# A change to a kernel

A Trainium2 kernel in raw Bass. Each change is traced through the code before it is run; then its result is given, and at the end why.

## The inputs

From the reference program:

~~~python
kernel_name = 'mk_gps_d1_gnn_r8_e2eb9b'
~~~

The reference program's inputs, by name, type and shape:

~~~text
x: float32 [6250, 256]
src: int32 [106250]
dst: int32 [106250]
edge_attr_64: float32 [106250, 64]
L0_gnn_u: float32 [64, 128]
L0_gnn_W1: float32 [448, 512]
L0_gnn_b1: float32 [512]
L0_gnn_W2: float32 [512, 256]
L0_gnn_b2: float32 [256]
L0_mix_Wq: float32 [4, 256, 256]
L0_mix_Wk: float32 [4, 256, 256]
L0_mix_Wv: float32 [4, 256, 256]
L0_mix_Wo: float32 [4, 256, 256]
L0_mix_bo: float32 [4, 256]
L0_mix_ln1_g: float32 [4, 256]
L0_mix_ln1_b: float32 [4, 256]
L0_mix_W1: float32 [4, 256, 1024]
L0_mix_b1: float32 [4, 1024]
L0_mix_W2: float32 [4, 1024, 256]
L0_mix_b2: float32 [4, 256]
L0_mix_ln2_g: float32 [4, 256]
L0_mix_ln2_b: float32 [4, 256]
L0_ffn_router_w: float32 [32, 256]
L0_ffn_router_b: float32 [32]
L0_ffn_W1: float32 [32, 256, 64]
L0_ffn_b1: float32 [32, 64]
L0_ffn_W2: float32 [32, 64, 256]
L0_ffn_b2: float32 [32, 256]
~~~

## The kernel

This version passes the check below. Parts that the changes do not touch are left out, as marked.

~~~python
from contextlib import ExitStack
import concourse.bass as bass
from concourse import mybir
F32 = mybir.dt.float32
F32R = mybir.dt.float32r
I32 = mybir.dt.int32
U32 = mybir.dt.uint32
ALU = mybir.AluOpType
ACT = mybir.ActivationFunctionType
AX = mybir.AxisListType.X
P = 125
TILES = 50
D = 256
KC = D // 128
PAIR = 2
GROUPS = TILES // PAIR
GT = PAIR * P
N = P * TILES
# ... lines 19 to 23 left out
EA = 64
EDGES = 106250
ECOL = EDGES // P
ROW = EA + 1
SEG = 512
SEGR = SEG // 128
ETILES = -(-EDGES // SEG)
ESEGS = ETILES + TILES - 1
CH = 17
CHUNKS = ECOL // CH
GH = 512
GHC = GH // 128
GLOB = 128
EXP = 32
# ... lines 38 to 43 stand in the diff
RND = 8388608.0
ROWS_LN = LAYERS * KC
NROW = 4 * ROWS_LN + LAYERS * FC + GHC + 1
NCONST = 9 + 128 // DH
SCALE = DH ** -0.25
SORT_DVE = 13
SPARE = ETILES * SEG - EDGES
SPARE_P = SPARE // 2
def build(nc, x, src, edge_attr, u, gW1, gb1, gW2, gb2, Wq, Wk, Wv, Wo, bo, ln1_g, ln1_b, mW1, mb1, mW2, mb2,
          ln2_g, ln2_b, rw, rb, fW1, fb1, fW2, fb2, out):
    edges_sorted = nc.dram_tensor("edges_sorted", (ETILES * SEG, ROW), F32, kind="Internal").ap()
    tokens_sorted = nc.dram_tensor("tokens_sorted", (N, YROW), F32, kind="Internal").ap()
    x_rows = x.rearrange("(p t) d -> p t d", t=TILES)
    edge_rows = edge_attr.rearrange("(p c) a -> p c a", c=ECOL)
    ctx = ExitStack()
    with ctx:
        def sb(name, shape, dt=F32, where=None):
            return (where or ctx).enter_context(nc.sbuf_tensor(name, shape, dt))
        def both(name, shape, where=None):
            return [sb(f"{name}_{n}", shape, F32R, where) for n in ("hi", "lo")]
        bank = [ctx.enter_context(nc.psum_tensor(f"bank{i}", [128, 512], F32)) for i in range(8)]
        PT, PQ, PQT, PM, PH0, PH1, PY, PS = bank
        PH = [PH0, PH1]
        res = sb("res", [P, TILES, YROW])
        ident = sb("ident", [128, 128])
        ones = sb("ones", [128, 128])
# ... lines 70 to 88 left out
        base = sb("base", [P, TILES])
        kcol = sb("kcol", [TILES, 4])
        cmp = sb("cmp", [TILES, ESEGS])
        stage = sb("stage", [P, 2, CH, ROW])
# ... lines 93 to 114 left out
        k_place = ExitStack()
        ksb = sb("ksb", [P, TILES, D], F32, k_place)
        k_place.close()
        pos_f = stage[:, 0, :, :].rearrange("p c r -> p (c r)")[:, 0:ECOL]
        tile_of = stage[:, 1, :, :].rearrange("p c r -> p (c r)")[:, 0:ECOL]
        k_place = ExitStack()
# ... lines 121 to 123 left out
        k_place.close()
        k_place = ExitStack()
        gn = sb("gn", [128, KC, D], F32, k_place)
        ct = sb("ct", [128, KC, 128], F32, k_place)
        mmat = both("mmat", [128, KC, D], k_place)
        mprod = sb("mprod", [128, KC, D], F32, k_place)
        qd = sb("qd", [P, PAIR, D], F32, k_place)
        qn = sb("qn", [P, PAIR, D], F32, k_place)
        qstat = sb("qstat", [P, 3, PAIR * HEADS], F32, k_place)
        qT = both("qT", [128, KC, GT], k_place)
        hid = [sb(f"hid{i}", [128, 2, GT], F32, k_place) for i in range(2)]
        hidh = [both(f"hidh{i}", [128, 2, GT], k_place) for i in range(2)]
        kmask = [sb(f"kmask{i}", [P, ECOL], F32, k_place) for i in range(2)]
# ... lines 137 to 174 stand in the diff
        fpos_i = sb("fpos_i", [P, TILES], I32)
        fexp = sb("fexp", [P, TILES])
# ... lines 177 to 183 stand in the diff
        hsT = sb("hsT", [EH + 1, P])
        orow = [sb(f"orow{i}", [P, D]) for i in range(3)]
        omiss = sb("omiss", [P, 1])
        oidx = [sb(f"oidx{i}", [P, 1], I32) for i in range(3)]
        def sems(names):
            return [ctx.enter_context(nc.semaphore(n)) for n in names.split()]
        src_loaded, x_loaded, rows_loaded, w_qk, w_vo, w_1, w_2 = sems("src_loaded x_loaded rows_loaded w_qk w_vo w_1 w_2")
        w_bias, gw_raw, rw_raw, f_w, attr0, attr1 = sems("w_bias gw_raw rw_raw f_w attr0 attr1")
        consts, cols_T, cols_ready, lcol_ready, e_conv = sems("consts cols_T cols_ready lcol_ready e_conv")
        r_zero, r_cnt, r_m, r_scan, r_mul, r_acc, sort_pe = sems("r_zero r_cnt r_m r_scan r_mul r_acc sort_pe")
        e_mask, e_rank, e_mul, e_acc = sems("e_mask e_rank e_mul e_acc")
        sort_dve, r_table, pos_ready, f_posi = sems("sort_dve r_table pos_ready f_posi")
        key_staged, scattered0, scattered1, spare_rows, spare_written = sems("key_staged scattered0 scattered1 spare_rows spare_written")
        ln_st, ln_step, ln_stats = sems("ln_st ln_step ln_stats")
        qk_hi, qk_lo, w1_hi, w1_lo, w2_hi, w2_lo, gw_hi = sems("qk_hi qk_lo w1_hi w1_lo w2_hi w2_lo gw_hi")
        gw_lo, = sems("gw_lo")
        xs_norm, h_xh, h_T, h_aff, h_hi, h_lo = sems("xs_norm h_xh h_T h_aff h_hi h_lo")
        a_K, a_ks, a_max, c_mbc = sems("a_K a_ks a_max c_mbc")
        g_dk, g_ek, g_xh, g_esum, g_pe = sems("g_dk g_ek g_xh g_esum g_pe")
        ctx_pe, ctx_dve, d_hi, d_lo = sems("ctx_pe ctx_dve d_hi d_lo")
        b_Q, b_soft, b_qe, b_qT, b_qhi, b_qlo, b_M = sems("b_Q b_soft b_qe b_qT b_qhi b_qlo b_M")
        b_x1, = sems("b_x1")
        b_H, b_gelu, b_hhi, b_hlo, b_Y, b_x2 = sems("b_H b_gelu b_hhi b_hlo b_Y b_x2")
        s_in0, s_in1, s_in2, s_in3, s_kb, s_oh, s_hi = sems("s_in0 s_in1 s_in2 s_in3 s_kb s_oh s_hi")
        s_lo, s_pe, s_add, s_ones = sems("s_lo s_pe s_add s_ones")
# ... lines 209 to 219 stand in the diff
            (lh, ll), (rh, rl) = left, right
            mm(o, lh, rh, start, False)
            mm(o, lh, rl, False, False)
            return mm(o, ll, rh, False, stop)
        def counted(eng, value):
            if isinstance(value, int):
                return value
            register = eng.alloc_register()
            eng.reg_mov(register, value)
            return register
        def at(halves, *where):
            return [h[where] for h in halves]
        def pipeline(eng, depth, body):
            for i in range(depth):
                body(i, lambda d, i=i: d <= i)
            with eng.Fori(depth, GROUPS) as i:
# ... lines 236 to 241 stand in the diff
        def h_attn(l, g):
            return l * (3 * GROUPS) + (g + GROUPS)
        def h_mlp(l, g):
            return l * (3 * GROUPS) + (g + 2 * GROUPS)
        def chunks(b, k=KC, n=GT):
            return b[:, 0:k * n].rearrange("p (k n) -> p k n", k=k)
# ... lines 248 to 251 left out
        block = ctx.enter_context(nc.Block())
        @block.sync
        def _(sp):
# ... lines 255 to 259 left out
            sp.dma_start(colrows[r:r + GHC, :], gb1.rearrange("(c f) -> c f", f=128)).then_inc(rows_loaded, 16)
            sp.dma_start(colrows[r + GHC:r + GHC + 1, :], u[0:1, :]).then_inc(rows_loaded, 16)
# ... lines 262 to 282 left out
            sp.wait_ge(b_x2, 2 * LAYERS * GROUPS)
            sp.wait_ge(ln_stats, LN_LAST)
            sp.dma_start(raw_g1[:, 0:2, :], gW1[0:D, :].rearrange("(k p) n -> p k n", p=128)).then_inc(gw_raw, 16)
            sp.dma_start(raw_g1[0:EA, 2, :], gW1[D:D + EA, :]).then_inc(gw_raw, 16)
            sp.dma_start(raw_gu[:, :], gW1[D + EA:D + EA + GLOB, :]).then_inc(gw_raw, 16)
            sp.dma_start(raw_g2[:, :, :], gW2.rearrange("(k p) n -> p k n", p=128)).then_inc(gw_raw, 16)
# ... lines 289 to 294 stand in the diff
            sp.wait_ge(spare_written, 16)
            def load_segment(n, slot):
                first = sp.value_load(efirst_i[0:1, bass.ds(n, 1)], min_val=0, max_val=(ETILES - 1) * SEG)
                if not (isinstance(n, int) and n < 4):
                    sp.wait_ge(s_lo, n - 3)
                    sp.wait_ge(s_kb, n - 3)
                sp.dma_start(rows_in[slot][:, :, :],
                             edges_sorted[bass.ds(first, SEG), :].rearrange("(p r) c -> p r c", r=SEGR)).then_inc(S_IN[slot], 16)
            for n in range(4):
                load_segment(n, n)
            with sp.Fori(1, ESEGS // 4) as q:
# ... lines 306 to 308 left out
            def load_x(g, slot):
                sp.dma_start(x_in[:, slot, :, :], x_rows[:, bass.ds(g * PAIR, PAIR), :]).then_inc(N_IN[slot], 16)
            load_x(0, 0)
            load_x(1, 1)
            with sp.Fori(1, GROUPS // 2) as q:
                for slot in range(2):
                    sp.wait_ge(n_x, 2 * (2 * q + (slot - 1)) - 1)
                    sp.wait_ge(n_xn, 2 * q + (slot - 1))
                    load_x(2 * q + slot, slot)
            sp.wait_ge(n_x, 2 * (GROUPS - 2) - 1)
# ... lines 319 to 345 stand in the diff
            nc.gpsimd.memset(eps[:, :], EPS).then_inc(consts, 1)
            nc.gpsimd.memset(blockmask[:, :], 0.0).then_inc(consts, 1)
            nc.gpsimd.memset(stage[:, 0, :, :], 0.0).then_inc(consts, 1)
            pool.wait_ge(consts, 4)
            nc.gpsimd.affine_select(out=ident[:, :], in_=ones[:, :], compare_op=ALU.is_equal, fill=0.0,
                                    base=0, pattern=[[-1, 128]], channel_multiplier=1).then_inc(consts, 1)
            nc.gpsimd.affine_select(out=tri[:, :], in_=ones[:, :], compare_op=ALU.is_gt, fill=0.0,
# ... lines 353 to 357 left out
            for tile, pattern, mult in ((iota_node, [[TILES, P]], 0), (iota_seg, [[1, ESEGS]], 0), (iota_part, [[1, 1]], 1)):
                nc.gpsimd.iota(tile[:, :], pattern=pattern, base=0, channel_multiplier=mult,
                               allow_small_or_imprecise_dtypes=True).then_inc(consts, 1)
            nc.gpsimd.memset(stage[:, 0, :, EA:ROW], -1.0).then_inc(spare_rows, 1)
            pool.wait_ge(spare_rows, 1)
            pool.dma_start(edges_sorted[EDGES:ETILES * SEG, :].rearrange("(p r) c -> p r c", r=SPARE // SPARE_P),
                           stage[0:SPARE_P, 0, 0:SPARE // SPARE_P, :]).then_inc(spare_written, 16)
            pool.wait_ge(spare_written, 16)
            def load_attr(c, slot):
                pool.dma_start(stage[:, slot, :, 0:EA], edge_rows[:, bass.ds(c * CH, CH), :]).then_inc(ATTR[slot], 16)
            def scatter(q, slot):
                c = 2 * q + slot
                nc.gpsimd.tensor_copy(idx[:, slot, :], pos_i[:, bass.ds(c * CH, CH)]).then_inc(key_staged, 1)
                nc.gpsimd.tensor_copy(stage[:, slot, :, EA], src_f[:, bass.ds(c * CH, CH)]).then_inc(key_staged, 1)
                staged, loaded = counted(pool, 2 * c + 2), counted(pool, 16 * q + 16)
                pool.wait_ge(pos_ready, 1)
                pool.wait_ge(key_staged, staged)
                pool.wait_ge(ATTR[slot], loaded)
                for j in range(CH):
                    nc.gpsimd.indirect_dma_start(
                        out=edges_sorted, out_offset=bass.IndirectOffsetOnAxis(ap=idx[:, slot, j:j + 1], axis=0),
                        in_=stage[:, slot, j, :], in_offset=None).then_inc(SCATTERED[slot], 16)
            nc.gpsimd.memset(pos_f, 0.0).then_inc(e_acc, 1)
            def place(b, slot):
                pool.wait_ge(e_rank, b + 1)
                nc.gpsimd.tensor_tensor(krank[slot][:, :], krank[slot][:, :], kmask[slot][:, :], ALU.mult).then_inc(e_mul, 1)
                pool.wait_ge(e_acc, b + 1)
                pool.wait_ge(e_mul, b + 1)
                nc.gpsimd.tensor_tensor(pos_f, pos_f, krank[slot][:, :], ALU.add).then_inc(e_acc, 1)
# ... lines 387 to 402 left out
            def seg_low(n, slot, turn):
# ... lines 404 to 406 left out
                if not (isinstance(n, int) and n < 2):
                    used = counted(pool, n - 1)
                    pool.wait_ge(spare_written, 16)
                    pool.wait_ge(S_IN[slot], loaded)
                    pool.wait_ge(s_oh, used)
                else:
                    pool.wait_ge(S_IN[slot], loaded)
                nc.gpsimd.tensor_tensor(kb[:, par, :], rows_in[slot][:, :, EA], tile, ALU.subtract).then_inc(s_kb, 1)
# ... lines 415 to 417 left out
                nc.gpsimd.tensor_tensor(ehl[par][:, :, EA + 2:2 * EA + 2], rows_in[slot][:, :, 0:EA],
                                        f32(ehl[par][:, :, 0:EA]), ALU.subtract).then_inc(s_lo, 1)
            for n in range(4):
                seg_low(n, n, 0)
            with pool.Fori(1, ESEGS // 4) as q:
# ... lines 423 to 425 left out
            nc.gpsimd.iota(res[:, :, D + 2], pattern=[[1, TILES]], base=0, channel_multiplier=TILES,
                           allow_small_or_imprecise_dtypes=True).then_inc(f_ones, 1)
            pool.wait_ge(f_ones, 1)
            pool.wait_ge(f_posi, 1)
            for t in range(TILES):
                nc.gpsimd.indirect_dma_start(
                    out=tokens_sorted, out_offset=bass.IndirectOffsetOnAxis(ap=fpos_i[:, t:t + 1], axis=0),
                    in_=res[:, t, :], in_offset=None).then_inc(f_scat, 16)
            def put(n, slot):
                rows, places = counted(pool, n + 1), counted(pool, 2 * n + 2)
                pool.wait_ge(f_scat, 16 * TILES)
                pool.wait_ge(f_row, rows)
                pool.wait_ge(f_idx, places)
# ... lines 439 to 449 stand in the diff
                return nc.scalar.activation(o, i, ACT.Identity, **kw)
            def normalise(o, st, g, done):
                for j in range(PAIR):
                    t = g * PAIR + j
                    a = ident_act(o[:, j, :], res[:, bass.ds(t, 1), 0:D].rearrange("p a d -> p (a d)"),
                                  scale=st[:, bass.ds(t, 1), 0:1].rearrange("p a d -> p (a d)"),
                                  bias=st[:, bass.ds(t, 1), 1:2].rearrange("p a d -> p (a d)"))
                a.then_inc(done, 1)
            def split_hi(o, i, loaded, count, done):
                act.wait_ge(loaded, count)
                nc.scalar.copy(o, i).then_inc(done, 1)
            act.wait_ge(consts, NCONST)
            act.wait_ge(cols_T, 1)
            nc.scalar.copy(cols[:, :], PS[:, 0:NROW]).then_inc(cols_ready, 1)
            act.wait_ge(ln_stats, 1)
            with act.Fori(0, GROUPS) as g:
                for j in range(PAIR):
                    t = g * PAIR + j
                    row = res[:, bass.ds(t, 1), 0:D].rearrange("p a d -> p (a d)")
                    a = ident_act(row, row, scale=xst[:, bass.ds(t, 1), 0:1].rearrange("p a d -> p (a d)"),
                                  bias=xst[:, bass.ds(t, 1), 1:2].rearrange("p a d -> p (a d)"))
                a.then_inc(xs_norm, 1)
            with act.Fori(0, LAYERS) as l:
                act.wait_ge(b_x2, l * (2 * GROUPS))
                split_hi(wqk[0][:, :, :], raw[:, 0:KC * 2 * D].rearrange("p (k n) -> p k n", k=KC), w_qk, 32 * l + 32, qk_hi)
                def affine_of(col, n):
                    act.wait_ge(h_T, n + 1)
                    act.wait_ge(h_lo, n)
                    for k in range(KC):
                        a = ident_act(affine[:, k, :], chunks(PT)[:, k, :], scale=lcol[:, col + k:col + k + 1],
                                      bias=lcol[:, col + KC + k:col + KC + k + 1])
                    a.then_inc(h_aff, 1)
                def h_high(n, read, count):
                    act.wait_ge(h_aff, n + 1)
                    act.wait_ge(read, count)
                    nc.scalar.copy(hT[0][:, :, :], affine[:, :, :]).then_inc(h_hi, 1)
                act.wait_ge(lcol_ready, 4 * l + 4)
                act.wait_ge(ln_stats, 2 * l + 2)
                def keys(i, live):
# ... lines 489 to 494 left out
                    if live(2):
                        n = l * GROUPS + (i - 2)
                        act.wait_ge(a_K, n + 1)
                        nc.scalar.copy(pair(ksb, i - 2), PQ[0:P, :].rearrange("p (j d) -> p j d", j=PAIR)).then_inc(a_ks, 1)
# ... lines 499 to 501 left out
                nc.scalar.copy(mbc[:, :], PS[0:P, 0:D]).then_inc(c_mbc, 1)
                def key_exp(g, slot):
# ... lines 504 to 508 left out
                    nc.scalar.activation(ek[:, slot, :, :], ek[:, slot, :, :], ACT.Exp, scale=SCALE).then_inc(g_ek, 1)
# ... lines 510 to 515 left out
                nc.scalar.copy(mmat[0][:, :, :], mprod[:, :, :]).then_inc(d_hi, 1)
                def attend(i, live):
# ... lines 518 to 520 left out
                    if live(3):
# ... lines 522 to 524 left out
                        nc.scalar.copy(qT[0][:, :, :], chunks(PQT)).then_inc(b_qhi, 1)
                    if live(2):
                        act.wait_ge(b_soft, 5 * (l * GROUPS + (i - 2)) + 2)
                        nc.scalar.activation(qd[:, :, :], qd[:, :, :], ACT.Exp, scale=SCALE).then_inc(b_qe, 1)
# ... lines 529 to 533 left out
                def mlp(i, live):
                    n2 = l * GROUPS + (i - 2)
                    def gelu(c):
# ... lines 537 to 539 left out
                        for j in range(2):
                            a = nc.scalar.activation(hid[c % 2][:, j, :], chunks(PH[c % 2])[:, j, :], ACT.Gelu,
                                                     bias=lcol[:, 4 * KC + 2 * c + j:4 * KC + 2 * c + j + 1])
                        a.then_inc(b_gelu, 1)
                        act.wait_ge(b_gelu, 4 * n2 + c + 1)
                        nc.scalar.copy(hidh[c % 2][0][:, :, :], hid[c % 2][:, :, :]).then_inc(b_hhi, 1)
# ... lines 546 to 561 left out
            nc.scalar.copy(g1[0][:, 0:2, :], raw_g1[:, 0:2, :]).then_inc(gw_hi, 1)
            nc.scalar.copy(g1[0][0:EA, 2, :], raw_g1[0:EA, 2, :]).then_inc(gw_hi, 1)
            nc.scalar.copy(g2[0][:, :, :], raw_g2[:, :, :]).then_inc(gw_hi, 1)
            act.wait_ge(rw_T, 1)
            nc.scalar.copy(rwT[:, :, :], chunks(PT, KC, EXP)).then_inc(rw_ready, 1)
            def seg_hi(n, slot, turn):
                act.wait_ge(S_IN[slot], 16 * turn + 16)
                if not (isinstance(n, int) and n < 2):
                    act.wait_ge(s_pe, n - 1)
                nc.scalar.copy(ehl[slot % 2][:, :, 0:EA], rows_in[slot][:, :, 0:EA]).then_inc(s_hi, 1)
# ... lines 572 to 577 left out
            def graph(i, live):
                if live(2):
                    for c in range(2):
# ... lines 581 to 583 left out
                        for j in range(2):
                            a = nc.scalar.activation(ghid[c][:, j, :], chunks(PH[c])[:, j, :], ACT.Relu,
                                                     bias=g1col[:, 2 * c + j:2 * c + j + 1])
                        a.then_inc(n_relu, 1)
                if live(1):
                    act.wait_ge(n_T, i)
                    act.wait_ge(n_H, 2 * (i - 1))
                    nc.scalar.copy(cT[0][:, 0:2, :], chunks(PT)).then_inc(n_hi, 1)
                    nc.scalar.copy(cT[0][0:EA, 2, :], PS[0:EA, 0:GT]).then_inc(n_hi, 1)
                if live(0):
                    act.wait_ge(n_T, i)
                    for slot in range(2):
                        act.wait_ge(N_IN[slot], 16 * ((i + 2 - slot) // 2))
                    for j in range(PAIR):
                        xin = x_in[:, bass.ds(i % 2, 1), j, :].rearrange("p a d -> p (a d)")
                        t = i * PAIR + j
                        a = ident_act(xn[:, j, :], xin, scale=xst[:, bass.ds(t, 1), 0:1].rearrange("p a d -> p (a d)"),
                                      bias=xst[:, bass.ds(t, 1), 1:2].rearrange("p a d -> p (a d)"))
                    a.then_inc(n_xn, 1)
                if live(2):
                    for c in range(2):
# ... lines 605 to 607 left out
                        nc.scalar.copy(ghh[c][0][:, :, :], ghid[c][:, :, :]).then_inc(n_hhi, 1)
            pipeline(act, 3, graph)
            act.wait_ge(ln_stats, LN_LAST + 1)
            def route(i, live):
                if live(0):
                    act.wait_ge(n_zT, i)
                    for j in range(PAIR):
                        row = res[:, bass.ds(i * PAIR + j, 1), :].rearrange("p a d -> p (a d)")
                        a = ident_act(zt[:, j, :], row[:, 0:D], scale=row[:, D:D + 1], bias=row[:, D + 1:D + 2])
                    a.then_inc(n_z, 1)
                if live(1):
                    act.wait_ge(n_zT, i)
# ... lines 620 to 639 stand in the diff
                for j in range(PAIR):
                    nc.vector.bn_stats(bn[:, bass.ds(t + j, 1), :].rearrange("p a d -> p (a d)"), tiles[j]).then_inc(ln_st, 1)
            def rstd_all(o, seq):
                steps = [0]
                def step(instruction):
                    instruction.then_inc(ln_step, 1)
                    steps[0] += 1
# ... lines 647 to 650 left out
                step(nc.vector.tensor_tensor(two_mean, bn[:, :, 1], bn[:, :, 4], ALU.add))
                step(nc.vector.tensor_tensor(half_diff, bn[:, :, 1], bn[:, :, 4], ALU.subtract))
                step(nc.vector.tensor_tensor(m2, bn[:, :, 2], bn[:, :, 5], ALU.add))
                stepped(2)
                step(nc.vector.tensor_tensor(diff2, half_diff, half_diff, ALU.mult))
                stepped()
                step(nc.vector.scalar_tensor_tensor(out=var_sum, in0=diff2, scalar=D / 4.0, in1=m2, op0=ALU.mult, op1=ALU.add))
                stepped()
                step(nc.vector.tensor_scalar(var, var_sum, 1.0 / D, EPS, ALU.mult, ALU.add))
                stepped()
                step(nc.vector.tensor_scalar(lnt_i[:, :], var.bitcast(I32), 1, None, ALU.logical_shift_right))
# ... lines 662 to 675 left out
                nc.vector.scalar_tensor_tensor(out=o[:, :, 1], in0=two_mean, scalar=-0.5, in1=o[:, :, 0],
                                               op0=ALU.mult, op1=ALU.mult).then_inc(ln_stats, 1)
# ... lines 678 to 682 left out
            def count_kinds(kinds, scrap, nk, width, segs, kind, kind_int, first_int, turn):
# ... lines 684 to 688 left out
                dve.wait_ge(sort_pe, 3 * turn + 1)
                nc.vector.tensor_copy(tot[:, 0:nk], PS[0:P, 64:64 + nk]).then_inc(sort_dve, 1)
                dve.wait_ge(sort_dve, SORT_DVE * turn + 1)
                nc.vector.tensor_tensor_scan(totinc[:, 0:nk], ones[0:P, 0:nk], tot[:, 0:nk], 0.0, ALU.mult, ALU.add).then_inc(sort_dve, 1)
                dve.wait_ge(sort_dve, SORT_DVE * turn + 2)
                nc.vector.tensor_tensor(base[:, 0:nk], totinc[:, 0:nk], tot[:, 0:nk], ALU.subtract).then_inc(sort_dve, 1)
                dve.wait_ge(sort_dve, SORT_DVE * turn + 3)
                nc.vector.tensor_tensor(base[:, 0:nk], base[:, 0:nk], PS[0:P, 0:nk], ALU.add).then_inc(sort_dve, 1)
                nc.vector.tensor_copy(kcol[0:nk, 0:1], PS[0:nk, 128:129]).then_inc(sort_dve, 1)
                dve.wait_ge(sort_dve, SORT_DVE * turn + 4)
                dve.wait_ge(sort_pe, 3 * turn + 2)
                nc.vector.tensor_scalar(kcol[0:nk, 1:2], PS[0:nk, 130:131], 1.0 / width, 0.5 / width - 0.5, ALU.mult, ALU.add).then_inc(sort_dve, 1)
                dve.wait_ge(sort_dve, SORT_DVE * turn + 6)
                nc.vector.tensor_scalar(kcol[0:nk, 2:3], kcol[0:nk, 1:2], RND, None, ALU.add).then_inc(sort_dve, 1)
                dve.wait_ge(sort_dve, SORT_DVE * turn + 7)
                nc.vector.tensor_scalar(kcol[0:nk, 3:4], kcol[0:nk, 2:3], -RND, None, ALU.add).then_inc(sort_dve, 1)
                dve.wait_ge(sort_dve, SORT_DVE * turn + 8)
                nc.vector.tensor_tensor(kcol[0:nk, 1:2], kcol[0:nk, 3:4], iota_part[0:nk, :], ALU.add).then_inc(sort_dve, 1)
                dve.wait_ge(sort_dve, SORT_DVE * turn + 9)
                nc.vector.tensor_scalar(cmp[0:nk, 0:segs], iota_seg[0:nk, 0:segs], kcol[0:nk, 1:2], None, ALU.is_ge).then_inc(sort_dve, 1)
                dve.wait_ge(sort_pe, 3 * turn + 3)
                nc.vector.tensor_scalar(kind[:, 0:segs], PS[:, 0:segs], -1.0, None, ALU.add).then_inc(sort_dve, 1)
                dve.wait_ge(sort_dve, SORT_DVE * turn + 11)
                nc.vector.tensor_copy(kind_int[:, 0:segs], kind[0:1, 0:segs]).then_inc(sort_dve, 1)
                nc.vector.tensor_tensor(segtmp[:, 0:segs], iota_seg[0:1, 0:segs], kind[0:1, 0:segs], ALU.subtract).then_inc(sort_dve, 1)
                dve.wait_ge(sort_dve, SORT_DVE * turn + 12)
                dve.wait_ge(sort_dve, SORT_DVE * turn + 13)
                nc.vector.tensor_scalar(first_int[:, 0:segs], segtmp[:, 0:segs], float(width), None, ALU.mult).then_inc(r_table, 1)
            def place_tokens(kinds, scr, pos, pos_int):
                nc.vector.memset(pos, 0.0).then_inc(r_zero, 1)
                dve.wait_ge(r_zero, 1)
                with dve.Fori(0, EXP) as b:
# ... lines 721 to 723 left out
                    nc.vector.tensor_tensor_scan(scr[1], ones[0:P, 0:TILES], scr[0],
                                                 base[:, bass.ds(b, 1)], ALU.mult, ALU.add).then_inc(r_scan, 1)
                    dve.wait_ge(r_scan, b + 1)
                    nc.vector.tensor_tensor(scr[2], scr[1], scr[0], ALU.mult).then_inc(r_mul, 1)
# ... lines 728 to 922 left out
            for i in range(2):
                nc.vector.memset(f32(ehl[i][:, :, EA:EA + 2]), 1.0).then_inc(s_ones, 1)
            dve.wait_ge(gw_hi, 3)
            nc.vector.tensor_tensor(g1[1][:, 0:2, :], raw_g1[:, 0:2, :], f32(g1[0][:, 0:2, :]), ALU.subtract).then_inc(gw_lo, 1)
            nc.vector.tensor_tensor(g1[1][0:EA, 2, :], raw_g1[0:EA, 2, :], f32(g1[0][0:EA, 2, :]), ALU.subtract).then_inc(gw_lo, 1)
            nc.vector.tensor_tensor(g2[1][:, :, :], raw_g2[:, :, :], f32(g2[0][:, :, :]), ALU.subtract).then_inc(gw_lo, 1)
            dve.wait_ge(gcol_pe, 1)
            nc.vector.tensor_tensor(g1col[:, :], PS[:, 0:2 * GHC:2], cols[:, NROW - 1 - GHC:NROW - 1], ALU.add).then_inc(gcol_ready, 1)
            dve.wait_ge(s_ones, 3)
            def seg_add(n, par):
# ... lines 933 to 936 left out
                nc.vector.tensor_tensor(o, o, [PS, PM][par][0:P, 0:2 * EA + 2], ALU.add).then_inc(s_add, 1)
# ... lines 938 to 957 left out
            def graph(i, live):
# ... lines 959 to 963 left out
                if live(0):
                    for slot in range(2):
                        dve.wait_ge(N_IN[slot], 16 * ((i + 2 - slot) // 2))
# ... lines 967 to 969 left out
                    nc.vector.tensor_scalar(crec[:, 0, :, :], sums[:, :, EA:EA + 1], 1.0, None, ALU.max).then_inc(n_an, 1)
                    nc.vector.tensor_tensor(asum[:, :, :], sums[:, :, 0:EA], sums[:, :, EA + 2:2 * EA + 2], ALU.add).then_inc(n_an, 1)
# ... lines 972 to 975 left out
                    nc.vector.tensor_tensor(an[:, :, :], asum[:, :, :], crec[:, 1, :, :].to_broadcast((P, PAIR, EA)), ALU.mult).then_inc(n_an, 1)
# ... lines 977 to 983 left out
                if live(1):
                    dve.wait_ge(n_hi, 2 * i)
                    nc.vector.tensor_tensor(cT[1][:, 0:2, :], chunks(PT), f32(cT[0][:, 0:2, :]), ALU.subtract).then_inc(n_lo, 1)
                    nc.vector.tensor_tensor(cT[1][0:EA, 2, :], PS[0:EA, 0:GT], f32(cT[0][0:EA, 2, :]), ALU.subtract).then_inc(n_lo, 1)
                if live(2):
                    for c in range(2):
                        dve.wait_ge(n_hhi, 2 * (i - 2) + c + 1)
                        nc.vector.tensor_tensor(ghh[c][1][:, :, :], ghid[c][:, :, :], f32(ghh[c][0][:, :, :]), ALU.subtract).then_inc(n_hlo, 1)
            pipeline(dve, 4, graph)
            rstd_all(res[:, :, D:D + 2], LN_LAST)
            with dve.Fori(0, GROUPS) as g:
                dve.wait_ge(n_log, g + 1)
                dve.wait_ge(n_top, 6 * g)
                nc.vector.tensor_tensor(logit[:, :, :], PM[0:P, 0:PAIR * EXP].rearrange("p (j e) -> p j e", j=PAIR),
                                        rb_b[:, :].unsqueeze(1).to_broadcast((P, PAIR, EXP)), ALU.add).then_inc(n_top, 1)
                biased, found = counted(dve, 6 * g + 1), counted(dve, 6 * g + 3)
                dve.wait_ge(rw_raw, 32)
                dve.wait_ge(n_top, biased)
                for j in range(PAIR):
                    nc.vector.max(best[:, j, :], logit[:, j, :]).then_inc(n_top, 1)
                dve.wait_ge(rw_raw, 32)
                dve.wait_ge(n_top, found)
                for j in range(PAIR):
                    nc.vector.max_index(besti[:, j, :], best[:, j, :], logit[:, j, :]).then_inc(n_top, 1)
                dve.wait_ge(n_top, 6 * g + 5)
                nc.vector.tensor_copy(res[:, bass.ds(g * PAIR, PAIR), D + 3], besti[:, :, 0]).then_inc(n_top, 1)
            dve.wait_ge(n_top, 6 * GROUPS)
            nc.vector.tensor_copy(fexp[:, :], res[:, :, D + 3]).then_inc(e_conv, 1)
            dve.wait_ge(e_conv, 6)
# ... lines 1013 to 1035 stand in the diff
                for j in range(PAIR):
                    for c in range(k):
                        a = nc.tensor.transpose(o[0:128, c, j * n:(j + 1) * n], i[:, j, c * 128:(c + 1) * 128], ident[0:n, 0:n])
                return a
            pe.wait_ge(consts, NCONST)
            pe.wait_ge(rows_loaded, 7 * 16)
            nc.tensor.transpose(PS[:, 0:NROW], colrows[:, :], ident[0:NROW, 0:NROW]).then_inc(cols_T, 1)
            def count_kinds(nk, segs, turn):
                pe.wait_ge(r_cnt, TILES if turn == 0 else TILES + nk)
                pe.wait_ge(cols_ready, 1)
                mm(PS[0:P, 0:nk], tri[0:P, 0:P], cnt[:, 0:nk], True, True)
                mm(PS[0:P, 64:64 + nk], ones[0:P, 0:P], cnt[:, 0:nk], True, True)
                mm(PS[0:nk, 128:130], cnt[:, 0:nk], ones[0:P, 0:2], True, True).then_inc(sort_pe, 1)
                pe.wait_ge(sort_dve, SORT_DVE * turn + 5)
                mm(PS[0:nk, 130:131], tri[0:nk, 0:nk], kcol[0:nk, 0:1], True, True).then_inc(sort_pe, 1)
                pe.wait_ge(sort_dve, SORT_DVE * turn + 10)
                pe.wait_ge(sort_dve, SORT_DVE * turn + 4)
                mm(PS[:, 0:segs], ones[0:nk, :], cmp[0:nk, 0:segs], True, True).then_inc(sort_pe, 1)
            count_kinds(TILES, ESEGS, 0)
            def xhat_T(n):
                pe.wait_ge(h_xh, n + 1)
                pe.wait_ge(h_aff, n)
                transposes(chunks(PT), xh[0], P).then_inc(h_T, 1)
            with pe.Fori(0, LAYERS) as l:
# ... lines 1060 to 1079 left out
                mm(PS[0:P, 0:D], ones[:, 0:P], dg[:, :, :].rearrange("p k n -> p (k n)"), True, True).then_inc(ctx_pe, 1)
# ... lines 1081 to 1199 left out
            def graph(i, live):
# ... lines 1201 to 1220 left out
                if live(3):
                    g = i - 3
                    pe.wait_ge(n_y, g)
                    for c in range(2):
                        pe.wait_ge(n_hlo, 2 * g + c + 1)
                        for m in range(2):
                            for j in range(PAIR):
                                a = mm3(PY[0:P, j * D:(j + 1) * D], at(ghh[c], slice(None), m, slice(j * P, (j + 1) * P)),
# ... lines 1229 to 1231 left out
            def route(i, live):
                if live(0):
                    pe.wait_ge(n_z, i + 1)
                    pe.wait_ge(n_zTs, i)
                    transposes(chunks(PQ), zt, P).then_inc(n_zT, 1)
                if live(1):
                    g = i - 1
                    pe.wait_ge(n_zTs, g + 1)
                    pe.wait_ge(n_top, 6 * g)
                    for j in range(PAIR):
                        for k in range(KC):
                            a = mm(PM[0:P, j * EXP:(j + 1) * EXP], zT[:, k, j * P:(j + 1) * P], rwT[:, k, :], k == 0, k == KC - 1)
                    a.then_inc(n_log, 1)
            pipeline(pe, 1, route)
# ... lines 1246 to 1273 stand in the diff
          "L0_mix_b2", "L0_mix_ln2_g", "L0_mix_ln2_b", "L0_ffn_router_w", "L0_ffn_router_b", "L0_ffn_W1", "L0_ffn_b1",
          "L0_ffn_W2", "L0_ffn_b2"]
def kernel(**inputs):
    import numpy as np
    import concourse.bacc as bacc
    from concourse.bass_utils import run_bass_kernel_spmd
# ... lines 1280 to 1285 left out
    args.append(nc.dram_tensor("nodes_out", (N, D), F32, kind="ExternalOutput").ap())
# ... lines 1287 to 1289 left out
~~~

## The check

Each version is built for the chip and then run in the instruction-level simulator with its race detector on. The run must end, and the outputs must be finite and agree with the reference within bounds. A version can fail by a data race, a semaphore race, a deadlock, NaN or inf, wrong values, a read of memory that it has not written, or a refusal by the build. The simulator fills memory that was never written with NaN and refuses most reads of bytes that still belong to an earlier tile.

## Change 1, to the kernel above

~~~diff
--- before.py
+++ after.py
@@ -38,6 +38,8 @@
 EH = 64
 YROW = D + 4
 FSEGS = TILES + EXP - 1
+YIN = 9
+OUTS = 3
 EPS = 1e-5
 LN_STEPS = 17
 RSQRT_MAGIC = float(0x5f3759df)
@@ -137,38 +139,43 @@
         krank = [sb(f"krank{i}", [P, ECOL], F32, k_place) for i in range(2)]
         k_place.close()
         layers.close()
+        fw1 = sb("fw1", [128, KC, EXP * EH])
+        fw2 = sb("fw2", [EH + 1, EXP * D])
         gnn = ExitStack()
         agg = sb("agg", [P, TILES, 2 * EA + 2], F32, gnn)
         g1 = both("g1", [128, 3, GH], gnn)
         g2 = both("g2", [128, GHC, D], gnn)
-        raw_g1 = sb("raw_g1", [128, 3, GH], F32, gnn)
-        raw_g2 = sb("raw_g2", [128, GHC, D], F32, gnn)
-        raw_gu = sb("raw_gu", [128, GH], F32, gnn)
         g1col = sb("g1col", [128, GHC], F32, gnn)
         gb2_b = sb("gb2_b", [P, D], F32, gnn)
-        rows_in = [sb(f"rows_in{i}", [128, SEGR, ROW], F32, gnn) for i in range(4)]
-        kb = sb("kb", [128, 2, SEGR], F32, gnn)
-        oh = [sb(f"oh{i}", [128, SEGR, P], F32R, gnn) for i in range(2)]
-        ehl = [sb(f"ehl{i}", [128, SEGR, 2 * EA + 2], F32R, gnn) for i in range(2)]
-        x_in = sb("x_in", [P, 2, PAIR, D], F32, gnn)
-        xn = sb("xn", [P, PAIR, D], F32, gnn)
         an = sb("an", [P, PAIR, EA], F32, gnn)
         asum = sb("asum", [P, PAIR, EA], F32, gnn)
         crec = sb("crec", [P, 2, PAIR, 1], F32, gnn)
-        cT = both("cT", [128, 3, GT], gnn)
-        ghid = [sb(f"ghid{i}", [128, 2, GT], F32, gnn) for i in range(2)]
-        ghh = [both(f"ghh{i}", [128, 2, GT], gnn) for i in range(2)]
-        zt = sb("zt", [P, PAIR, D], F32, gnn)
-        zT = sb("zT", [128, KC, GT], F32, gnn)
         rwT = sb("rwT", [128, KC, EXP], F32, gnn)
         rw_in = sb("rw_in", [EXP, D], F32, gnn)
         rb_b = sb("rb_b", [P, EXP], F32, gnn)
         logit = sb("logit", [P, PAIR, EXP], F32, gnn)
         best = sb("best", [P, PAIR, 8], F32, gnn)
         besti = sb("besti", [P, PAIR, 8], U32, gnn)
+        staged = stage[:, :, :, :].rearrange("p s c r -> p (s c r)")
+        x_in = staged[:, 0:2 * PAIR * D].rearrange("p (s j d) -> p s j d", s=2, j=PAIR)
+        xn = staged[:, 2 * PAIR * D:3 * PAIR * D].rearrange("p (j d) -> p j d", j=PAIR)
+        early = ExitStack()
+        raw_g1 = sb("raw_g1", [128, 3, GH], F32, early)
+        raw_g2 = sb("raw_g2", [128, GHC, D], F32, early)
+        raw_gu = sb("raw_gu", [128, GH], F32, early)
+        rows_in = [sb(f"rows_in{i}", [128, SEGR, ROW], F32, early) for i in range(4)]
+        kb = sb("kb", [128, 2, SEGR], F32, early)
+        oh = [sb(f"oh{i}", [128, SEGR, P], F32R, early) for i in range(2)]
+        ehl = [sb(f"ehl{i}", [128, SEGR, 2 * EA + 2], F32R, early) for i in range(2)]
+        early.close()
+        late = ExitStack()
+        cT = both("cT", [128, 3, GT], late)
+        ghid = [sb(f"ghid{i}", [128, 2, GT], F32, late) for i in range(2)]
+        ghh = [both(f"ghh{i}", [128, 2, GT], late) for i in range(2)]
+        zt = sb("zt", [P, PAIR, D], F32, late)
+        zT = sb("zT", [128, KC, GT], F32, late)
+        late.close()
         gnn.close()
-        fw1 = sb("fw1", [128, KC, EXP * EH])
-        fw2 = sb("fw2", [EH + 1, EXP * D])
         fb1_r = sb("fb1_r", [1, EXP * EH])
         fscr = [sb(f"fscr{i}", [P, TILES]) for i in range(3)]
         fpos = sb("fpos", [P, TILES])
@@ -177,7 +184,7 @@
         fkind = sb("fkind", [128, FSEGS])
         fkind_i = sb("fkind_i", [1, FSEGS], I32)
         ffirst_i = sb("ffirst_i", [1, FSEGS], I32)
-        yin = [sb(f"yin{i}", [P, YROW]) for i in range(3)]
+        yin = [sb(f"yin{i}", [P, YROW]) for i in range(YIN)]
         zs = sb("zs", [P, D])
         zsT = sb("zsT", [128, KC, P])
         hs = sb("hs", [P, EH])
@@ -209,11 +216,12 @@
         gcol_pe, gcol_ready, n_in0, n_in1, n_xn, n_an, n_T = sems("gcol_pe gcol_ready n_in0 n_in1 n_xn n_an n_T")
         n_hi, n_lo, n_H, n_relu, n_hhi, n_hlo, n_Y, n_x, n_y = sems("n_hi n_lo n_H n_relu n_hhi n_hlo n_Y n_x n_y")
         n_z, n_zT, n_zTs, n_log, n_top, rw_T, rw_ready = sems("n_z n_zT n_zTs n_log n_top rw_T rw_ready")
-        f_bias, f_ones, f_scat, f_in0, f_in1, f_in2, f_z = sems("f_bias f_ones f_scat f_in0 f_in1 f_in2 f_z")
+        F_IN = [ctx.enter_context(nc.semaphore(f"f_in{i}")) for i in range(YIN)]
+        f_bias, f_ones, f_scat, f_z = sems("f_bias f_ones f_scat f_z")
         f_T, f_zT, f_h, f_hs, f_hT, f_hTs, f_o = sems("f_T f_zT f_h f_hs f_hT f_hTs f_o")
         f_row, f_idx, f_out0, f_out1, f_out2 = sems("f_row f_idx f_out0 f_out1 f_out2")
         ATTR, SCATTERED, S_IN = [attr0, attr1], [scattered0, scattered1], [s_in0, s_in1, s_in2, s_in3]
-        N_IN, F_IN, F_OUT = [n_in0, n_in1], [f_in0, f_in1, f_in2], [f_out0, f_out1, f_out2]
+        N_IN, F_OUT = [n_in0, n_in1], [f_out0, f_out1, f_out2]
         def mm(o, left, right, start, stop):
             return nc.tensor.matmul(o, left, right, start=start, stop=stop, skip_group_check=True)
         def mm3(o, left, right, start, stop):
@@ -236,6 +244,17 @@
                 body(i, lambda d: True)
             for i in range(GROUPS, GROUPS + depth):
                 body(i, lambda d, i=i: i - d < GROUPS)
+        def segments(eng, depth, body):
+            def step(q, r, live):
+                body(live, lambda d: (YIN * q + (r - d), (r - d) % YIN, q if r >= d else q - 1,
+                                      (r - d) % OUTS, YIN // OUTS * q + (r - d) // OUTS))
+            for r in range(YIN):
+                step(0, r, lambda d, r=r: d <= r)
+            with eng.Fori(1, FSEGS // YIN) as q:
+                for r in range(YIN):
+                    step(q, r, lambda d: True)
+            for r in range(depth):
+                step(FSEGS // YIN, r, lambda d, r=r: d > r)
         LN_LAST = 1 + 2 * LAYERS + 1
         def h_keys(l, g):
             return l * (3 * GROUPS) + g
@@ -289,6 +308,11 @@
             sp.dma_start(gb2_b[:, :], gb2.rearrange("(a n) -> a n", a=1).to_broadcast((P, D))).then_inc(gw_raw, 16)
             sp.dma_start(rw_in[:, :], rw).then_inc(rw_raw, 16)
             sp.dma_start(rb_b[:, :], rb.rearrange("(a n) -> a n", a=1).to_broadcast((P, EXP))).then_inc(rw_raw, 16)
+            for k in range(KC):
+                sp.dma_start(fw1[:, k, :].rearrange("p (e h) -> p e h", h=EH),
+                             fW1[:, k * 128:(k + 1) * 128, :].rearrange("e p h -> p e h")).then_inc(f_w, 16)
+            sp.dma_start(fw2[0:EH, :].rearrange("p (e h) -> p e h", h=D), fW2.rearrange("e p h -> p e h")).then_inc(f_w, 16)
+            sp.dma_start(fw2[EH:EH + 1, :], fb2.rearrange("(a e) h -> a (e h)", a=1)).then_inc(f_w, 16)
             sp.wait_ge(r_table, 1)
             for slot in range(2):
                 sp.wait_ge(SCATTERED[slot], 16 * CH * (CHUNKS // 2))
@@ -319,27 +343,22 @@
             sp.wait_ge(n_xn, GROUPS - 2)
             load_x(GROUPS - 1, 0)
             sp.wait_ge(n_top, 6 * GROUPS)
-            for k in range(KC):
-                sp.dma_start(fw1[:, k, :].rearrange("p (e h) -> p e h", h=EH),
-                             fW1[:, k * 128:(k + 1) * 128, :].rearrange("e p h -> p e h")).then_inc(f_w, 16)
-            sp.dma_start(fw2[0:EH, :].rearrange("p (e h) -> p e h", h=D), fW2.rearrange("e p h -> p e h")).then_inc(f_w, 16)
             sp.dma_start(fb1_r[:, :], fb1.rearrange("(a e) h -> a (e h)", a=1)).then_inc(f_w, 16)
-            sp.dma_start(fw2[EH:EH + 1, :], fb2.rearrange("(a e) h -> a (e h)", a=1)).then_inc(f_w, 16)
             sp.wait_ge(f_scat, 16 * TILES)
             sp.wait_ge(r_table, 2)
             def load_tokens(n, slot):
                 first = sp.value_load(ffirst_i[0:1, bass.ds(n, 1)], min_val=0, max_val=N - P)
                 rows = tokens_sorted[bass.ds(first, P), :]
                 if not isinstance(n, int):
-                    used, placed = counted(sp, n - 2), counted(sp, 2 * (n - 2))
+                    used, placed = counted(sp, n - (YIN - 1)), counted(sp, 2 * (n - (YIN - 1)))
                     sp.wait_ge(f_row, used)
                     sp.wait_ge(f_idx, placed)
                 sp.dma_start(yin[slot][:, :], rows).then_inc(F_IN[slot], 16)
-            for n in range(3):
+            for n in range(YIN):
                 load_tokens(n, n)
-            with sp.Fori(1, FSEGS // 3) as q:
-                for slot in range(3):
-                    load_tokens(3 * q + slot, slot)
+            with sp.Fori(1, FSEGS // YIN) as q:
+                for slot in range(YIN):
+                    load_tokens(YIN * q + slot, slot)
         @block.gpsimd
         def _(pool):
             nc.gpsimd.memset(ones[:, :], 1.0).then_inc(consts, 1)
@@ -439,11 +458,11 @@
                 nc.gpsimd.indirect_dma_start(
                     out=out, out_offset=bass.IndirectOffsetOnAxis(ap=oidx[slot][:, :], axis=0),
                     in_=orow[slot][:, :], in_offset=None, bounds_check=N - 1, oob_is_err=False).then_inc(F_OUT[slot], 16)
-            with pool.Fori(0, FSEGS // 3) as q:
-                for slot in range(3):
-                    put(3 * q + slot, slot)
-            for slot in range(3):
-                pool.wait_ge(F_OUT[slot], 16 * (FSEGS // 3))
+            with pool.Fori(0, FSEGS // OUTS) as q:
+                for slot in range(OUTS):
+                    put(OUTS * q + slot, slot)
+            for slot in range(OUTS):
+                pool.wait_ge(F_OUT[slot], 16 * (FSEGS // OUTS))
         @block.scalar
         def _(act):
             def ident_act(o, i, **kw):
@@ -620,20 +639,24 @@
                     act.wait_ge(n_log, i - 1)
                     nc.scalar.copy(zT[:, :, :], chunks(PQ)).then_inc(n_zTs, 1)
             pipeline(act, 1, route)
-            def expert(n, slot, turn):
-                act.wait_ge(F_IN[slot], 16 * turn + 16)
-                act.wait_ge(f_T, n)
-                y = yin[slot]
-                ident_act(zs[:, :], y[:, 0:D], scale=y[:, D:D + 1], bias=y[:, D + 1:D + 2]).then_inc(f_z, 1)
-                act.wait_ge(f_h, n + 1)
-                act.wait_ge(f_hT, n)
-                nc.scalar.activation(hs[:, :], PM[0:P, 0:EH], ACT.Relu).then_inc(f_hs, 1)
-                act.wait_ge(f_hT, n + 1)
-                act.wait_ge(f_o, n)
-                nc.scalar.copy(hsT[0:EH, :], PQT[0:EH, 0:P]).then_inc(f_hTs, 1)
-            with act.Fori(0, FSEGS // 3) as q:
-                for slot in range(3):
-                    expert(3 * q + slot, slot, q)
+            def expert(live, seg):
+                if live(3):
+                    n = seg(3)[0]
+                    act.wait_ge(f_hT, n + 1)
+                    act.wait_ge(f_o, n)
+                    nc.scalar.copy(hsT[0:EH, :], PQT[0:EH, 0:P]).then_inc(f_hTs, 1)
+                if live(2):
+                    n = seg(2)[0]
+                    act.wait_ge(f_h, n + 1)
+                    act.wait_ge(f_hT, n)
+                    nc.scalar.activation(hs[:, :], PM[0:P, 0:EH], ACT.Relu).then_inc(f_hs, 1)
+                if live(0):
+                    n, slot, turn, _, _ = seg(0)
+                    act.wait_ge(F_IN[slot], 16 * turn + 16)
+                    act.wait_ge(f_T, n)
+                    y = yin[slot]
+                    ident_act(zs[:, :], y[:, 0:D], scale=y[:, D:D + 1], bias=y[:, D + 1:D + 2]).then_inc(f_z, 1)
+            segments(act, 3, expert)
         @block.vector
         def _(dve):
             def moments(tiles, t):
@@ -1013,23 +1036,24 @@
             count_kinds(fexp[:, :], fscr[0][:, :], EXP, P, FSEGS, fkind, fkind_i, ffirst_i, 1)
             place_tokens(fexp[:, :], [t[:, :] for t in fscr], fpos[:, :], fpos_i[:, :])
             nc.vector.memset(hsT[EH:EH + 1, :], 1.0).then_inc(f_bias, 1)
-            def expert(n, slot, turn):
-                y = yin[slot]
-                dve.wait_ge(f_T, n + 1)
-                nc.vector.tensor_copy(zsT[:, :, :], chunks(PT, KC, P)).then_inc(f_zT, 1)
-                dve.wait_ge(f_idx, 2 * n)
-                dve.wait_ge(F_IN[slot], 16 * turn + 16)
-                nc.vector.tensor_scalar(omiss[:, :], y[:, D + 3:D + 4], fkind[0:P, bass.ds(n, 1)], float(4 * N),
-                                        ALU.not_equal, ALU.mult).then_inc(f_idx, 1)
-                dve.wait_ge(f_idx, 2 * n + 1)
-                dve.wait_ge(F_OUT[slot], 16 * turn)
-                nc.vector.tensor_tensor(oidx[slot][:, :], omiss[:, :], y[:, D + 2:D + 3], ALU.add).then_inc(f_idx, 1)
-                dve.wait_ge(f_o, n + 1)
-                nc.vector.scalar_tensor_tensor(out=orow[slot][:, :], in0=PY[0:P, 0:D], scalar=0.0, in1=y[:, 0:D],
-                                               op0=ALU.max, op1=ALU.add).then_inc(f_row, 1)
-            with dve.Fori(0, FSEGS // 3) as q:
-                for slot in range(3):
-                    expert(3 * q + slot, slot, q)
+            def expert(live, seg):
+                if live(4):
+                    n, slot, turn, oslot, oturn = seg(4)
+                    y = yin[slot]
+                    dve.wait_ge(f_idx, 2 * n)
+                    dve.wait_ge(F_IN[slot], 16 * turn + 16)
+                    nc.vector.tensor_scalar(omiss[:, :], y[:, D + 3:D + 4], fkind[0:P, bass.ds(n, 1)], float(4 * N),
+                                            ALU.not_equal, ALU.mult).then_inc(f_idx, 1)
+                    dve.wait_ge(f_idx, 2 * n + 1)
+                    dve.wait_ge(F_OUT[oslot], 16 * oturn)
+                    nc.vector.tensor_tensor(oidx[oslot][:, :], omiss[:, :], y[:, D + 2:D + 3], ALU.add).then_inc(f_idx, 1)
+                    dve.wait_ge(f_o, n + 1)
+                    nc.vector.scalar_tensor_tensor(out=orow[oslot][:, :], in0=PY[0:P, 0:D], scalar=0.0, in1=y[:, 0:D],
+                                                   op0=ALU.max, op1=ALU.add).then_inc(f_row, 1)
+                if live(1):
+                    dve.wait_ge(f_T, seg(1)[0] + 1)
+                    nc.vector.tensor_copy(zsT[:, :, :], chunks(PT, KC, P)).then_inc(f_zT, 1)
+            segments(dve, 4, expert)
         @block.tensor
         def _(pe):
             def transposes(o, i, n, k=KC):
@@ -1246,28 +1270,36 @@
             count_kinds(EXP, FSEGS, 1)
             pe.wait_ge(f_w, 16 * 5)
             pe.wait_ge(f_bias, 1)
-            def expert(n, slot):
-                e = pe.value_load(fkind_i[0:1, bass.ds(n, 1)], min_val=0, max_val=EXP - 1)
-                pe.wait_ge(f_z, n + 1)
-                pe.wait_ge(f_zT, n)
-                for k in range(KC):
-                    a = nc.tensor.transpose(PT[:, k * P:(k + 1) * P], zs[:, k * 128:(k + 1) * 128], ident[0:P, 0:P])
-                a.then_inc(f_T, 1)
-                pe.wait_ge(f_zT, n + 1)
-                mm(PM[0:P, 0:EH], ones[0:1, 0:P], fb1_r[0:1, bass.ds(e * EH, EH)], True, False)
-                for k in range(KC):
-                    a = mm(PM[0:P, 0:EH], zsT[:, k, :], fw1[:, k, bass.ds(e * EH, EH)], False, k == KC - 1)
-                a.then_inc(f_h, 1)
-                pe.wait_ge(f_bias, 1)
-                pe.wait_ge(f_hs, n + 1)
-                nc.tensor.transpose(PQT[0:EH, 0:P], hs[:, :], ident[0:P, 0:P]).then_inc(f_hT, 1)
-                pe.wait_ge(f_hTs, n + 1)
-                pe.wait_ge(f_row, n)
-                mm(PY[0:P, 0:D], hsT[:, :], fw2[:, bass.ds(e * D, D)], True, True).then_inc(f_o, 1)
+            def expert(live, seg):
+                if live(4):
+                    n = seg(4)[0]
+                    e = pe.value_load(fkind_i[0:1, bass.ds(n, 1)], min_val=0, max_val=EXP - 1)
+                    pe.wait_ge(f_hTs, n + 1)
+                    pe.wait_ge(f_row, n)
+                    mm(PY[0:P, 0:D], hsT[:, :], fw2[:, bass.ds(e * D, D)], True, True).then_inc(f_o, 1)
+                if live(3):
+                    hidden = counted(pe, seg(3)[0] + 1)
+                    pe.wait_ge(f_bias, 1)
+                    pe.wait_ge(f_hs, hidden)
+                    nc.tensor.transpose(PQT[0:EH, 0:P], hs[:, :], ident[0:P, 0:P]).then_inc(f_hT, 1)
+                if live(2):
+                    n = seg(2)[0]
+                    e = pe.value_load(fkind_i[0:1, bass.ds(n, 1)], min_val=0, max_val=EXP - 1)
+                    pe.wait_ge(f_hs, n)
+                    pe.wait_ge(f_zT, n + 1)
+                    mm(PM[0:P, 0:EH], ones[0:1, 0:P], fb1_r[0:1, bass.ds(e * EH, EH)], True, False)
+                    for k in range(KC):
+                        a = mm(PM[0:P, 0:EH], zsT[:, k, :], fw1[:, k, bass.ds(e * EH, EH)], False, k == KC - 1)
+                    a.then_inc(f_h, 1)
+                if live(1):
+                    n = seg(1)[0]
+                    pe.wait_ge(f_z, n + 1)
+                    pe.wait_ge(f_zT, n)
+                    for k in range(KC):
+                        a = nc.tensor.transpose(PT[:, k * P:(k + 1) * P], zs[:, k * 128:(k + 1) * 128], ident[0:P, 0:P])
+                    a.then_inc(f_T, 1)
             pe.wait_ge(r_table, 2)
-            with pe.Fori(0, FSEGS // 3) as q:
-                for slot in range(3):
-                    expert(3 * q + slot, slot)
+            segments(pe, 4, expert)
     return nc
 INPUTS = ["x", "src", "edge_attr_64", "L0_gnn_u", "L0_gnn_W1", "L0_gnn_b1", "L0_gnn_W2", "L0_gnn_b2", "L0_mix_Wq", "L0_mix_Wk",
           "L0_mix_Wv", "L0_mix_Wo", "L0_mix_bo", "L0_mix_ln1_g", "L0_mix_ln1_b", "L0_mix_W1", "L0_mix_b1", "L0_mix_W2",
~~~

### Trace

1. Hunks in order.
 - New constants: YIN=9, OUTS=3.
 - `fw1` and `fw2` are allocated before `gnn`. `x_in` and `xn` become views of `stage`. `early` (raw weights, `rows_in`, `kb`, `oh`, `ehl`) and `late` (`cT`, `ghid`, `ghh`, `zt`, `zT`) share one address range.
 - `yin` grows to nine buffers and `F_IN` to nine semaphores. A `segments` helper is added.
 - SP loads `fw1`/`fw2` earlier, and `load_tokens` uses lag YIN-1.
 - Pool loops use OUTS.
 - ACT, DVE and PE expert code becomes pipelined over `zs`, `zsT`, `hs`, `hsT`, PT, PM, PQT and PY.

2. `segments` counts. FSEGS = 50+32-1 = 81, and 81/9 = 9 exactly. Prologue r=0..8 has `d <= r`. The loop runs q=1..8. The tail is `step(9, r)` with `d > r`, r=0..3. Stage d=4 handles n=r-4: 0..4 in the prologue, 9q-4..9q+4 in the loop, and 77..80 in the tail. Stage d=0 ends at 80. Each segment occurs once per stage.

3. Slot numbers. For q=1, r=2, d=4: n=7, slot (-2)%9=7, turn 0, oslot (-2)%3=1, oturn 3+(-1)=2. Segment 7 is 3*2+1, so they agree. For tail r=0, d=4: n=77, slot 5, turn 8, oslot 2, oturn 27-2=25, and 3*25+2=77. Pool's `put(OUTS * q + slot, slot)` runs q=0..26 and closes on 16*27, matching.

4. Can the new order deadlock? In steady step r, PE does out(r-4), transpose hs(r-3), hidden(r-2), transpose zs(r-1).
 - PE out needs `f_hTs` r-3, from ACT step r-1, and `f_row` r-4, from DVE step r-1.
 - PE hs transpose needs `f_hs` r-2, from ACT step r-1 (relu of r-3).
 - PE hidden needs `f_hs` r-2 and `f_zT` r-1, both from step r-1.
 - PE zs transpose needs `f_z` r, from ACT step r-1.
 - ACT in step r needs `f_hT` r-2, `f_o` r-3, `f_h` r-1 and `f_T` r, all from PE step r.
 - DVE needs `f_o` r-3 and `f_T` r, also from PE step r.

 PE depends only on step r-1, so there is no cycle. At r=0 PE and DVE do nothing and ACT writes `zs` after `F_IN[0]`>=16. At the tail's r=3 only PE out(80) and DVE out(80) remain.

5. WAR on each single buffer.
 - `zs`: `act.wait_ge(f_T, n)` covers it.
 - `zsT(r-1)` overwrites what hidden(r-2) reads. DVE waits `f_T` r, and PE issues those transposes after hidden. The Trainium skill's TensorE page has MATMULs completing in program order, so the read is over.
 - `hs(n)`: `act.wait_ge(f_hT, n)`. `hsT(n)`: `act.wait_ge(f_o, n)`.
 - PT: PE waits `f_zT` n. PM: `pe.wait_ge(f_hs, n)`. PY: `f_row` n.
 - PQT: the hs transpose for r-3 has no `f_hTs` wait of its own, but live(4) just before it waited `f_hTs` r-3, so the copy of r-4 is complete. For n=0 live(4) is off and there is no earlier expert copy.

 Each bank has one owner at a time.

6. Do nine `yin` slots recycle safely? Load n=9 goes to slot 0 and waits `f_row` >= 1 and `f_idx` >= 2. Segment 0 is then finished on DVE, and ACT's read of `yin[0]` is upstream of `f_o` 1. Load 80 waits `f_row` 72, covering segment 71 in slot 8. The next `F_IN[slot]` increment thus follows both waits on its previous value, which also answers the semaphore-race question. `orow`/`oidx` wait `F_OUT[oslot]` 16*oturn, for example 16 for n=3, the completed write of segment 0.

7. `f_w`: 2 for `fw1`, 1+1 for `fw2`, 1 for `fb1_r`, making 5, against `pe.wait_ge(f_w, 16 * 5)`. Equal.

8. Early `fw1`/`fw2` (16384+32768 = 49152 bytes) land on the layers area. SP has first waited `b_x2` at 2*LAYERS*GROUPS and `ln_stats` LN_LAST. The last `b_x2` follows the PE's last Y product, and ACT's gelu and copies are upstream of that. Nothing in `gnn` overlaps them, because they are allocated before it.

9. Shifted `gnn` buffers. `agg` now begins 49152 bytes in, and `early` roughly 50 KB later, near 99.5 KB. It may cover what was `kmask`/`krank`, which Pool's `place` uses. The raw loads wait only on `b_x2` and `ln_stats` before `r_table`. Does Pool finish `place` before that? The DVE lines that wait on the last `e_acc` and raise `pos_ready` are left out, and so are the layer buffers before `k_place`. This remains an unconfirmed race risk.

10. `early` against `late`. `late` offsets: `cT` 0-6000, `ghid` to 10000, `ghh` to 18000, `zt` to 20048, `zT` to 22048. `early`: `raw_g1` to 6144, `raw_g2` to 10240, `raw_gu` to 12288, `rows_in` to 16448, `kb` to 16480, `oh` to 20480, `ehl` to 24640.
 - The first `late` write is ACT's `cT[0]` at i=1 after `act.wait_ge(n_T, i)`. PE gives n_T after its segment products and `raw_gu` products, having taken in `xn`/`an`.
 - DVE's `an` follows in its queue the `gw_lo` subtractions, the `oh` work and all `seg_add`.
 - Pool's final reads of `rows_in` are behind `s_kb`/`s_lo`, which the consumers of `oh`/`ehl` must take. The exact PE waits are left out.
 - `ghid`, `ghh`, `zt` and `zT` come later still.

 On the printed lines the overlay is ordered.

11. `x_in`/`xn` on `stage`: 2*17*65=2210 floats, of which x_in takes 1024 and xn 512, ending at 1536. SP waited `SCATTERED[slot]` at 16*17*25 for both slots before the segments, and load_x follows. All 50 chunks have left stage. ACT's first `xn` waits `N_IN[0]` 16, which carries that order. Every byte of `x_in` read is loaded under the same view. The name `staged` inside `scatter` is a local assignment and does not clash.

12. Tail buffers now lie on `agg` instead of raw weights. `fb1_r` takes 8192 bytes, and nine `yin` take 9360. Their writers come after `n_top` 6*GROUPS, or on DVE after its `agg` reads, or behind `F_IN`. Nothing reads `agg` then.

13. Space and builder. `gnn` now ends about 124 KB past the layers base, up from about 103 KB. `res` is 52000, `stage` 8840, and the other permanent buffers are partly left out, so the total cannot be formed. PE has 36 `value_load` calls in all; the Trainium skill does not say how many registers are available. Semaphores grow by six. Operands keep their engines, and PSUM writes stay fp32.

14. Weighing: no certain fault is found. The riskiest new access is the pipelined rewrite of `zsT` and PQT, closed by `dve.wait_ge(f_T, seg(1)[0] + 1)` and live(4)'s `pe.wait_ge(f_hTs, n + 1)`. Left over are the unseen order of the last `krank` use against the shifted raw loads, then SBUF space or registers. A pass is expected.

Verdict before the run: it passes the check (chance of passing: 76 in 100).

### Result

The version passed the check.

## Why change 1 passed

A near version was refused by the build:

~~~text
AssertionError: ran out of SBUF while allocating tensor x_in (dt.float32[125, 2, 2, 256]); need 4096B, have 1792B (base=227552, top=229344)
  line 1313, in kernel: build(nc, *args)
  line 158, in build: x_in = sb("x_in", [P, 2, PAIR, D], F32, gnn)
  line 63, in sb: return (where or ctx).enter_context(nc.sbuf_tensor(name, shape, dt))
~~~

From that version to this one:

~~~diff
--- before.py
+++ after.py
@@ -142,28 +142,13 @@
         fw1 = sb("fw1", [128, KC, EXP * EH])
         fw2 = sb("fw2", [EH + 1, EXP * D])
-        fb1_r = sb("fb1_r", [1, EXP * EH])
         gnn = ExitStack()
         agg = sb("agg", [P, TILES, 2 * EA + 2], F32, gnn)
         g1 = both("g1", [128, 3, GH], gnn)
         g2 = both("g2", [128, GHC, D], gnn)
-        raw_g1 = sb("raw_g1", [128, 3, GH], F32, gnn)
-        raw_g2 = sb("raw_g2", [128, GHC, D], F32, gnn)
-        raw_gu = sb("raw_gu", [128, GH], F32, gnn)
         g1col = sb("g1col", [128, GHC], F32, gnn)
         gb2_b = sb("gb2_b", [P, D], F32, gnn)
-        rows_in = [sb(f"rows_in{i}", [128, SEGR, ROW], F32, gnn) for i in range(4)]
-        kb = sb("kb", [128, 2, SEGR], F32, gnn)
-        oh = [sb(f"oh{i}", [128, SEGR, P], F32R, gnn) for i in range(2)]
-        ehl = [sb(f"ehl{i}", [128, SEGR, 2 * EA + 2], F32R, gnn) for i in range(2)]
-        x_in = sb("x_in", [P, 2, PAIR, D], F32, gnn)
-        xn = sb("xn", [P, PAIR, D], F32, gnn)
         an = sb("an", [P, PAIR, EA], F32, gnn)
         asum = sb("asum", [P, PAIR, EA], F32, gnn)
         crec = sb("crec", [P, 2, PAIR, 1], F32, gnn)
-        cT = both("cT", [128, 3, GT], gnn)
-        ghid = [sb(f"ghid{i}", [128, 2, GT], F32, gnn) for i in range(2)]
-        ghh = [both(f"ghh{i}", [128, 2, GT], gnn) for i in range(2)]
-        zt = sb("zt", [P, PAIR, D], F32, gnn)
-        zT = sb("zT", [128, KC, GT], F32, gnn)
         rwT = sb("rwT", [128, KC, EXP], F32, gnn)
         rw_in = sb("rw_in", [EXP, D], F32, gnn)
@@ -172,5 +157,25 @@
         best = sb("best", [P, PAIR, 8], F32, gnn)
         besti = sb("besti", [P, PAIR, 8], U32, gnn)
+        staged = stage[:, :, :, :].rearrange("p s c r -> p (s c r)")
+        x_in = staged[:, 0:2 * PAIR * D].rearrange("p (s j d) -> p s j d", s=2, j=PAIR)
+        xn = staged[:, 2 * PAIR * D:3 * PAIR * D].rearrange("p (j d) -> p j d", j=PAIR)
+        early = ExitStack()
+        raw_g1 = sb("raw_g1", [128, 3, GH], F32, early)
+        raw_g2 = sb("raw_g2", [128, GHC, D], F32, early)
+        raw_gu = sb("raw_gu", [128, GH], F32, early)
+        rows_in = [sb(f"rows_in{i}", [128, SEGR, ROW], F32, early) for i in range(4)]
+        kb = sb("kb", [128, 2, SEGR], F32, early)
+        oh = [sb(f"oh{i}", [128, SEGR, P], F32R, early) for i in range(2)]
+        ehl = [sb(f"ehl{i}", [128, SEGR, 2 * EA + 2], F32R, early) for i in range(2)]
+        early.close()
+        late = ExitStack()
+        cT = both("cT", [128, 3, GT], late)
+        ghid = [sb(f"ghid{i}", [128, 2, GT], F32, late) for i in range(2)]
+        ghh = [both(f"ghh{i}", [128, 2, GT], late) for i in range(2)]
+        zt = sb("zt", [P, PAIR, D], F32, late)
+        zT = sb("zT", [128, KC, GT], F32, late)
+        late.close()
         gnn.close()
+        fb1_r = sb("fb1_r", [1, EXP * EH])
         fscr = [sb(f"fscr{i}", [P, TILES]) for i in range(3)]
         fpos = sb("fpos", [P, TILES])
@@ -308,5 +313,4 @@
                              fW1[:, k * 128:(k + 1) * 128, :].rearrange("e p h -> p e h")).then_inc(f_w, 16)
             sp.dma_start(fw2[0:EH, :].rearrange("p (e h) -> p e h", h=D), fW2.rearrange("e p h -> p e h")).then_inc(f_w, 16)
-            sp.dma_start(fb1_r[:, :], fb1.rearrange("(a e) h -> a (e h)", a=1)).then_inc(f_w, 16)
             sp.dma_start(fw2[EH:EH + 1, :], fb2.rearrange("(a e) h -> a (e h)", a=1)).then_inc(f_w, 16)
             sp.wait_ge(r_table, 1)
@@ -339,4 +343,6 @@
             sp.wait_ge(n_xn, GROUPS - 2)
             load_x(GROUPS - 1, 0)
+            sp.wait_ge(n_top, 6 * GROUPS)
+            sp.dma_start(fb1_r[:, :], fb1.rearrange("(a e) h -> a (e h)", a=1)).then_inc(f_w, 16)
             sp.wait_ge(f_scat, 16 * TILES)
             sp.wait_ge(r_table, 2)
~~~

The tightest place is SBUF space. Moving `fw1` and `fw2` (16384 + 32768 bytes) out of the tail and below `gnn` keeps them live together with everything in `gnn`. In the near version `fb1_r` (8192) stood there too and nothing was overlaid, so the allocator stood at 227552 of 229344 when `x_in` asked for 4096.

This version makes `x_in` and `xn` views of `stage`. `early.close()` lets `cT`, `ghid`, `ghh`, `zt` and `zT` (22048 bytes) reuse the 24640 bytes of `early`, and `fb1_r` moves behind `gnn.close()`. Counted back from the message without padding, the layers base is about 98048. The new peak of the `gnn` phase is 49152 + 50352 + 24640 above it, about 222192, some 7 KB below the top. With `fb1_r` still in front it would be about 230384, too much (not run).

The reuse also needs order. `fb1_r` now lies on `agg`, so its load follows `sp.wait_ge(n_top, 6 * GROUPS)`. `x_in` is loaded after SP's waits on both `SCATTERED` counts. The rule, no more bytes than the top, comes from the message. The pipelined expert loop stays ordered by its counted waits.

On a chip. No chip run of this version is shown, and a pass in the simulator leaves that open.

The trace in hindsight. The forecast was right. Steps 4 to 6 carried the loop: PE in step r needs only results of step r-1, and load 80 waits for `f_row` 72. Steps 10 to 12 carried the overlays; recounted, `early` is 24640 bytes, `late` 22048 and the `stage` views end at float 1536 of 2210. Step 13 left the space total open because permanent buffers are left out. The build settles space and the 36 `value_load` calls. The pass settles step 9's doubt about `krank` under the raw loads for the simulator alone. Steps 9 and 10 rested on left-out waits.

To carry over. When weights are loaded earlier so that they live together with another phase's buffers, add up the new SBUF peak. For each overlay that pays for it, find the wait that puts the last old access before the first new write.
